# A change to a kernel

A Trainium2 kernel in raw Bass. Each change is traced through the code before it is run; then its result is given, and at the end why.

## The inputs

From the reference program:

~~~python
kernel_name = 'mk_perceiver_d1_seqx_r8_c32f46'
~~~

The reference program's inputs, by name, type and shape:

~~~text
x: float32 [128, 32, 128]
ctx_1024: float32 [128, 257, 128]
mask_Bx1x1xS2_if1: int32 [128, 1, 1, 257]
L0_xattn_Wq: float32 [128, 128]
L0_xattn_bq: float32 [128]
L0_xattn_Wk: float32 [128, 128]
L0_xattn_bk: float32 [128]
L0_xattn_Wv: float32 [128, 128]
L0_xattn_bv: float32 [128]
L0_xattn_Wo: float32 [128, 128]
L0_xattn_bo: float32 [128]
L0_attn_W_qkv: float32 [128, 384]
L0_attn_b_qkv: float32 [384]
L0_attn_W_out: float32 [128, 128]
L0_attn_b_out: float32 [128]
L0_ffn_router_w: float32 [4, 128, 4]
L0_ffn_router_b: float32 [4, 4]
L0_ffn_ln_g: float32 [4, 4, 128]
L0_ffn_ln_b: float32 [4, 4, 128]
L0_ffn_w1: float32 [4, 4, 128, 512]
L0_ffn_b1: float32 [4, 4, 512]
L0_ffn_w2: float32 [4, 4, 512, 128]
L0_ffn_b2: float32 [4, 4, 128]
~~~

## The kernel

This version passes the check below. Parts that the changes do not touch are left out, as marked.

~~~python
import struct
from contextlib import ExitStack
import concourse.bass as bass
from concourse import mybir
F32 = mybir.dt.float32
F16 = mybir.dt.float16
I32 = mybir.dt.int32
ALU = mybir.AluOpType
ACT = mybir.ActivationFunctionType
AX = mybir.AxisListType
P = 128
D = 128
H = 16
DH = D // H
G = 4
GH = H // G
GD = GH * DH
SQ = 32
# ... lines 19 to 22 left out
def wait(eng, sem, value):
    if not isinstance(value, int) or value > 0:
        eng.wait_ge(sem, value)
# ... lines 26 to 42 left out
RSTD_STEPS = 12
def inverse_deviation(dve, seed, rstd, work, tmp, var, done, base):
    newton(dve, rstd, work, tmp, done, emit_rstd(dve, seed, rstd, work, var, done, base))
    dve.wait_ge(done, base + RSTD_STEPS)
def build(nc, x, ctx, mask, Wq, bq, Wk, bk, Wv, bv, Wo, bo, W_qkv, b_qkv, W_out, b_out,
          router_w, router_b, ln_g, ln_b, w1, b1, w2, b2, out):
    B, _, _ = x.shape
    SK = ctx.shape[1]
    KM = SK - 1
    KC = KM // P
    T = B * SQ
    NT = T // P
    PB = P // SQ
# ... lines 56 to 61 left out
    with ExitStack() as whole:
        def sb(scope, name, shape, dt):
            return scope.enter_context(nc.sbuf_tensor(name, shape, dt))
        def sem(name):
            return whole.enter_context(nc.semaphore(name))
        pair = [whole.enter_context(nc.psum_tensor(f"pair{i}", [P, 1024], F32)) for i in range(4)]
        bank = [pair[i // 2][:, 512 * (i % 2):512 * (i % 2) + 512] for i in range(8)]
        xs = sb(whole, "xs", [P, NT, D], F32)
        ident = sb(whole, "ident", [P, P], F32)
        ident16 = sb(whole, "ident16", [P, P], F16)
        seed = sb(whole, "seed", [P, 2, NT], I32)
# ... lines 73 to 79 left out
        CW = 16 * (4 + 2 * GH)
        boutR = sb(whole, "boutR", [P, D], F32)
        st2 = sb(whole, "st2", [P, NT, 6], F32)
        c_w, c_st = sem("c_w"), sem("c_st")
        PARTS = 3
        NROW = PARTS * GD
        NB4 = 4 * PB
        mv2 = sb(whole, "mv2", [P, NT, 2], F32)
        rs2, rw2, rt2, nb2 = (sb(whole, f"rs2_{i}", [P, NT], F32) for i in range(4))
        xm = sb(whole, "xm", [P, 4, D], F32)
        xmT = sb(whole, "xmT", [P, 4 * P], F32)
# ... lines 91 to 97 stand in the diff
        k2_d = nc.dram_tensor("k2_parts_dram", [2, G, GD, PARTS, 4 * P], F16, kind="Internal").ap()
        v2_d = nc.dram_tensor("v2_dram", [2, NB4, SQ, D], F32, kind="Internal").ap()
        c_ln, c_xm = sem("c_ln"), sem("c_xm")
        c_xT, c_xTc, c_pq, c_pv = sem("c_xT"), sem("c_xTc"), sem("c_pq"), sem("c_pv")
        c_hi, c_lo, c_vn = sem("c_hi"), sem("c_lo"), sem("c_vn")
# ... lines 103 to 107 left out
        def blocks_first(t):
            return t.rearrange("p (b q) -> p q b", q=SQ)
# ... lines 110 to 124 left out
        def place_queries_keys(sp, m2):
            rows = DH * PARTS
# ... lines 127 to 137 left out
        KROW, SROW = NROW + 1, NROW + 2
# ... lines 139 to 221 left out
        RB, TB = pair[0], pair[1]
        WB, OB, MB = bank[4:6], bank[6], bank[7]
        OW = 2 * H * DE
        LB = OB[:, OW:OW + G * PB]
# ... lines 226 to 911 left out
        L, E, _, F = w1.shape
        FC = F // P
        LE = L * E
        SHIFT = 2
        w1p = sb(whole, "w1p", [P, LE + SHIFT, 2, F], F16)
        w2p = sb(whole, "w2p", [P, LE + SHIFT, 2, FC, D], F16)
        w1f = w1p[:, :, :, :].rearrange("p x s f -> p (x s f)").bitcast(F32).rearrange("p (x f) -> p x f", f=F)
        w2f = w2p[:, :, :, :, :].rearrange("p x s c h -> p (x s c h)").bitcast(F32).rearrange("p (x f) -> p x f", f=F)
        rwf = sb(whole, "rwf", [P, L, E], F32)
        rows = sb(whole, "rows", [P, P], F32)
# ... lines 922 to 927 stand in the diff
            qkh = [qkh[0], [sb(S, f"qkh1{k}", [P, 4 * P], F16) for k in range(2)]]
            qkl = [qkl[0], [sb(S, f"qkl1{k}", [P, 4 * P], F16) for k in range(2)]]
            vn = [vn[0], sb(S, "vn1", [P, 4, D], F32)]
            Q2 = [Q2[0], sb(S, "Q2_1", [NROW, G, GH, SQ, NB4], F16)]
            K2 = [K2[0], sb(S, "K2_1", [NROW, G, 4 * P], F16)]
            V2 = [V2[0], sb(S, "V2_1", [P, NB4, G, GD], F32)]
            dif = [sb(S, f"dif{i}", [P, PB, G, SQ], F32) for i in range(2)]
            mx2 = [sb(S, f"mx2_{i}", [P, PB, G], F32) for i in range(2)]
            sm2 = [sb(S, f"sm2_{i}", [P, PB, G], F32) for i in range(4)]
            rc2 = [sb(S, f"rc2_{i}", [P, PB, G], F32) for i in range(4)]
            pr = [sb(S, f"pr{i}", [P, PB, G, SQ], F32) for i in range(4)]
            pT = [sb(S, f"pT{i}", [P, PB * P], F32) for i in range(2)]
# ... lines 940 to 945 stand in the diff
            c_tr, c_trc, c_o, c_oc, c_on, c_oT, c_y, c_yr = (sem("c_tr"), sem("c_trc"), sem("c_o"), sem("c_oc"),
                                                             sem("c_on"), sem("c_oT"), sem("c_y"), sem("c_yr"))
            WRN = 16 * 2 * PARTS
            class Step:
                def __init__(self, it, c):
                    self.it, self.c, self.s = it, c, 2 * it + c
                def block(self, k):
                    b = Tokens4(self.it, self.c + k)
                    return b if not isinstance(b.n, int) or 0 <= b.n < NBLK else None
                def fresh(self, k):
                    b = self.block(k)
                    return b if b and not (isinstance(b.n, int) and b.n == 0) else None
# ... lines 958 to 979 left out
            with nc.Block() as block:
                @block.sync
                def _(sp):
                    sp.wait_ge(c_pool, 1)
                    sp.dma_start(rows[0:LE, :], ln_g.rearrange("l e h -> (l e) h")).then_inc(e_row, 16)
                    sp.dma_start(rows[32:32 + LE, :], ln_b.rearrange("l e h -> (l e) h")).then_inc(e_row, 16)
                    sp.dma_start(rows[64:64 + LE * FC, :], b1.rearrange("l e (c f) -> (l e c) f", f=P)).then_inc(e_row, 16)
                    sp.dma_start(rwf[:, :, :], router_w.rearrange("l h e -> h l e")).then_inc(e_small, 16)
                    sp.dma_start(rbR[:, :, :].rearrange("p l e -> p (l e)"),
                                 router_b.rearrange("(a l) e -> a (l e)", a=1).broadcast_to((P, LE))).then_inc(e_small, 16)
                    for r in (0, 32):
                        sp.dma_start(b2f[r:r + LE, :], b2.rearrange("l e h -> (l e) h")).then_inc(e_small, 16)
                    w1_rows = w1.rearrange("l e h f -> h (l e) f")
                    w2_rows = w2.rearrange("l e (c f) h -> f (l e c) h", f=P)
                    def step(st):
                        f, new = st.block(2), st.fresh(2)
                        v = st.fresh(1)
                        if v:
                            wait(sp, c_o, 4 * (v.n - 1))
                            sp.wait_ge(c_pool, 3)
                            sp.wait_ge(c_vw[v.m2], 16 * (v.d2 + 1))
                            place_values(sp, v.m2)
                        if new:
                            for k in range(2):
                                write_queries_keys(sp, f.n, f.d2, f.m2, k)
                            write_values(sp, f.n, f.m2)
                            sp.wait_ge(c_pool, 3)
                            sp.wait_ge(c_wr[f.m2], WRN * (f.d2 + 1))
                            wait(sp, c_s, 4 * f.n - 4)
                            place_queries_keys(sp, f.m2)
                        if f:
                            n = LE // NBLK
                            own = bass.ds(n * f.n + SHIFT, n)
                            sp.dma_start(w1f[:, own, :], w1_rows[:, bass.ds(n * f.n, n), :]).then_inc(e_w, 16)
                            sp.dma_start(w2f[:, own, :].rearrange("p x (c h) -> p (x c) h", c=FC),
                                         w2_rows[:, bass.ds(FC * n * f.n, FC * n), :]).then_inc(e_w, 16)
                    blocks(step)(sp)
                    sp.wait_ge(e_row, 48)
                    sp.wait_ge(e_small, 64)
                    sp.wait_ge(e_w, 16 * 2 * NBLK)
# ... lines 1020 to 1025 stand in the diff
                    def step(st):
                        f = st.block(2)
                        for w in range(4):
                            sc, nm, tr, pv, ot, y = side_by_side(st, w)
                            if f and w == 0:
                                pool.wait_ge(c_wm, 3)
                                wait(pool, c_on, GH * (4 * st.s - 1))
                                pool.wait_ge(c_xm, 4 * f.n + 4)
                                blk = bass.ds(4 * f.n, 4)
                                pool.tensor_tensor(xs[:, blk, :], xs[:, blk, :], boutR[:, :].unsqueeze(1).broadcast_to((P, 4, D)),
                                                   ALU.add).then_inc(c_bias, 1)
                            if pv is not None:
                                i, r = (w + 1) % 2, (w - 1) % 4
                                pool.wait_ge(c_rc, pv + 1)
                                pool.wait_ge(c_oc, pv + 1)
                                pool.wait_ge(c_bias, f.n + 1 if f else NBLK)
                                wait(pool, c_oT, pv - 1)
                                for h in range(GH):
                                    own = slice(SQ * h, SQ * (h + 1))
                                    pool.tensor_tensor(on2[i][own, :, :, :], of[i][own, :, :, h, :],
# ... lines 1046 to 1051 stand in the diff
                    def step(st):
# ... lines 1053 to 1058 stand in the diff
                            if f and w in (1, 2):
                                k = w - 1
                                act.wait_ge(c_pq, 2 * f.n + w)
                                wait(act, c_wr[f.m2], WRN * f.d2)
# ... lines 1063 to 1066 left out
                                act.activation(out, src, ACT.Identity, bias=bqk_c[:, k:k + 1]).then_inc(c_hi, 1)
                            if f and w == 3:
                                act.wait_ge(c_pv, f.n + 1)
                                wait(act, c_vw[f.m2], 16 * f.d2)
                                act.activation(vn[f.m2][:, :, :], bank[0][:, :].rearrange("p (t c) -> p t c", t=4),
                                               ACT.Copy).then_inc(c_vn, 1)
                            if w == 3 and st.block(3):
# ... lines 1074 to 1077 left out
                                for k in range(4):
                                    t = bass.ds(4 * b.n + k, 1)
                                    act.activation(xm[:, k, :], xs[:, t, :].rearrange("p a c -> p (a c)"), ACT.Identity,
                                                   scale=rs2[:, t], bias=nb2[:, t]).then_inc(c_xm, 1)
# ... lines 1082 to 1091 left out
                            if sc is not None:
                                i = (w + 2) % 4
                                act.wait_ge(c_dif, sc + 1)
                                wait(act, c_tr, sc - 3)
                                act.activation(pr[i][:, :, :, :], dif[w % 2][:, :, :, :], ACT.Exp).then_inc(c_exp, 1)
                    blocks(step)(act)
                @block.vector
                def _(dve):
                    def prepare():
                        dve.wait_ge(c_st, NT)
                        dve.bn_aggr(mv2[:, NT - 1, :], st2[:, NT - 1, :]).then_inc(c_ln, 1)
                        dve.wait_ge(c_ln, NT + RSTD_STEPS + 1)
# ... lines 1104 to 1113 stand in the diff
                                dve.wait_ge(c_s, sc + 1)
                                dve.tensor_reduce(mx2[i][:, :, :], sv, AX.X, ALU.max).then_inc(c_mx, 1)
                                dve.wait_ge(c_mx, sc + 1)
                                wait(dve, c_exp, sc - 1)
                                dve.tensor_tensor(dif[i][:, :, :, :], sv, mx2[i][:, :, :].unsqueeze(3).broadcast_to((P, PB, G, SQ)),
                                                  ALU.subtract).then_inc(c_dif, 1)
# ... lines 1120 to 1133 left out
                            if ot is not None:
                                dve.wait_ge(c_on, GH * (ot + 1))
                                wait(dve, c_y, ot - 1)
                                dve.transpose(out=oT2[w % 2][:, :, :].rearrange("p b q -> p (b q)"),
                                              in_=on2[w % 2][:, :, :, :].rearrange("p b g d -> p (b g d)")).then_inc(c_oT, 1)
                            if y is not None:
                                dve.wait_ge(c_y, y + 1)
                                dve.wait_ge(c_bias, (st.block(0) if w == 3 else st.block(-1)).n + 1)
                                dve.tensor_tensor(xs[:, bass.ds(y, 1), :], bank[7][:, 0:D].unsqueeze(1),
                                                  xs[:, bass.ds(y, 1), :], ALU.add).then_inc(c_yr, 1)
                                dve.wait_ge(c_yr, y + 1)
# ... lines 1145 to 1156 stand in the diff
                                if w == 2:
                                    pe.wait_ge(c_qk[m], 16 * (GH + 1) * (bl.d2 + 1))
                                wait(pe, c_dif, sc - 1)
                                t = (w + 2) % 4
                                for b in range(PB):
                                    for g in range(G):
                                        last = pe.matmul(bank[2 + w % 2][:, (b * G + g) * SQ:(b * G + g + 1) * SQ],
                                                         Q2[m][:, g, :, :, t * PB + b].rearrange("k h q -> k (h q)"),
                                                         K2[m][:, g, (t * PB + b) * SQ:(t * PB + b + 1) * SQ], start=True, stop=True)
                                last.then_inc(c_s, 1)
                            if f and w == 0:
                                wait(pe, c_vn, f.n)
                                pe.wait_ge(c_xm, 4 * f.n + 4)
                                for k in range(4):
                                    last = pe.transpose(bank[0][:, k * P:(k + 1) * P], xm[:, k, :], ident[:, :])
# ... lines 1172 to 1176 left out
                            if f and w == 3:
                                for k in range(4):
                                    last = pe.matmul(bank[0][:, k * D:(k + 1) * D], xmT[:, k * P:(k + 1) * P], Wqkv[:, 2 * D:E3],
                                                     start=True, stop=True)
                                last.then_inc(c_pv, 1)
                            if tr is not None:
                                pe.wait_ge(c_exp, tr + 1)
                                wait(pe, c_trc, tr - 1)
                                for b in range(PB):
                                    last = pe.transpose(bank[4 + w % 2][:, b * P:(b + 1) * P],
# ... lines 1187 to 1193 left out
                            if pv is not None:
                                bl = st.block((w - 1) // 4)
# ... lines 1196 to 1199 left out
                                wait(pe, c_oc, pv)
                                t = (w - 1) % 4
                                for b in range(PB):
                                    last = pe.matmul(bank[6][:, b * P:(b + 1) * P],
                                                     pT[(w + 1) % 2][:, b * P:(b + 1) * P],
# ... lines 1205 to 1328 stand in the diff
            mv4 = [sb(S, f"mv4_{i}", [P, 4, 2], F32) for i in range(2)]
            rs4 = [sb(S, f"rs4_{i}", [P, 4], F32) for i in range(2)]
            rw4 = [sb(S, f"rw4_{i}", [P, 4], F32) for i in range(2)]
            rt4, sd4 = (sb(S, f"rt4_{i}", [P, 4], F32) for i in range(2))
# ... lines 1333 to 1335 left out
            lg, lc, sL, z, th, sel, sel2, rank = (sb(S, n, [P, 4, E], F32)
# ... lines 1337 to 1339 left out
            gt, ge = (sb(S, n, [P, 4, E, E], F32) for n in ("gt", "ge"))
# ... lines 1341 to 1348 left out
            LNS = 8 + RSTD_STEPS
# ... lines 1350 to 1353 left out
            RSTEPS = 14
# ... lines 1355 to 1408 left out
            with nc.Block() as block:
                @block.sync
                def _(sp):
                    for b in range(NBLK):
                        sp.wait_ge(d_acc, ACC0 + 4 * E * (LAST + b + 1))
                        sp.dma_start(out_tiles[:, 4 * b:4 * b + 4, :], hs[:, 4 * b:4 * b + 4, :]).then_inc(o_out, 16)
                    sp.wait_ge(o_out, 16 * NBLK)
                @block.gpsimd
                def _(pool):
                    def unit(u, v, f, third, e, final):
                        if u:
                            h = FC // 2
                            pool.wait_ge(d_hi, 2 * u.n + 1)
                            wait(pool, d_y, u.n - 1)
                            pool.tensor_tensor(gl[u.m2][:, 0:h, :], gf[u.m2][:, 0:h, :], gh[u.m2][:, 0:h, :],
                                               ALU.subtract).then_inc(d_loP, 1)
                    steps(pool, unit)
                @block.scalar
                def _(act):
                    def unit(u, v, f, third, e, final):
                        if u:
                            for c in range(FC):
                                act.wait_ge(d_h, FC * u.n + c + 1)
                                if c == 0:
                                    wait(act, d_loP, u.n - 1)
                                    wait(act, d_loD, u.n - 1)
                                act.activation(gf[u.m2][:, c, :], hb[c][:, :], ACT.Gelu, scale=1.0 / WS,
                                               bias=b1c[:, u.step.expert(u.e), c]).then_inc(d_g, 1)
                                if c % 2 == 1:
                                    wait(act, d_y, u.n - 1)
                                    act.wait_ge(d_g, FC * u.n + c + 1)
                                    act.activation(gh[u.m2][:, c - 1:c + 1, :], gf[u.m2][:, c - 1:c + 1, :],
                                                   ACT.Copy).then_inc(d_hi, 1)
                        if f and e == 1:
                            act.wait_ge(d_xT, f.n + 1)
                            wait(act, d_h, FC * E * (f.n - 1))
                            act.activation(xh[f.m2][:, :], tbk[:, :], ACT.Copy).then_inc(d_xh, 1)
# ... lines 1446 to 1451 stand in the diff
                    def deviations(f):
                        base = LNS * f.n
                        mv, rs, rw = mv4[f.m2], rs4[f.m2], rw4[f.m2]
                        dve.wait_ge(d_acc, 4 * E * f.n + 4 * E)
                        for k in range(4):
                            dve.bn_stats(st4[:, k, :], hs[:, f.tile(k), :].rearrange("p a c -> p (a c)")).then_inc(d_ln, 1)
                        dve.wait_ge(d_ln, base + 4)
                        dve.memset(turn[:, :], 0.0)
                        for k in range(4):
                            dve.bn_aggr(mv[:, k, :], st4[:, k, :]).then_inc(d_ln, 1)
                        dve.wait_ge(d_ln, base + 8)
                        inverse_deviation(dve, seed, rs[:, :], rw[:, :], rt4[:, :], mv[:, :, 1], d_ln, base + 8)
                    def normalise(f, final):
                        mv, rs = mv4[f.m2], rs4[f.m2]
                        dve.wait_ge(d_ln, LNS * f.n + LNS)
                        wait(dve, d_xT, f.n)
                        for k in range(4):
                            dve.tensor_scalar(xc[:, k, :], hs[:, f.tile(k), :].rearrange("p a c -> p (a c)"),
                                              mv[:, k, 0:1], rs[:, k:k + 1], ALU.subtract, ALU.mult).then_inc(d_x, 1)
                        if final:
# ... lines 1472 to 1477 stand in the diff
                        wait(dve, d_y, u.n - 1)
                        dve.scalar_tensor_tensor(gl[u.m2][:, h:FC, :], gf[u.m2][:, h:FC, :], 1.0, gh[u.m2][:, h:FC, :],
                                                 ALU.mult, ALU.subtract).then_inc(d_loD, 1)
                    def combine(v, final):
                        dve.wait_ge(d_y, v.n + 1)
                        dve.wait_ge(d_acc, 4 * v.n + ACC0)
                        dve.wait_ge(d_comb, v.step.n + 1)
                        if final and v.e == 0:
                            due = v.step.n - LAST + 2
                            dve.wait_ge(d_sum, min(due, NBLK) if isinstance(due, int) else due)
                        for k in range(4):
                            t = hs[:, v.step.tile(k), :].rearrange("p a c -> p (a c)")
                            dve.scalar_tensor_tensor(t, yb[v.m2][:, k * D:(k + 1) * D], comb[v.step.m2][:, k, v.e:v.e + 1],
                                                     t, ALU.mult, ALU.add).then_inc(d_acc, 1)
                    def route(f):
                        base = RSTEPS * f.n
# ... lines 1494 to 1496 left out
                        own = lambda t: t[:, :, :].unsqueeze(3).broadcast_to((P, 4, E, E))
# ... lines 1498 to 1515 left out
                        dve.tensor_reduce(rank[:, :, :], gt[:, :, :, :], AX.X, ALU.add).then_inc(d_r, 1)
                        dve.wait_ge(d_r, base + 10)
                        dve.tensor_scalar(sel[:, :, :], rank[:, :, :], 1.5, None, ALU.is_lt).then_inc(d_r, 1)
                        dve.wait_ge(d_r, base + 11)
                        dve.tensor_tensor(sL[:, :, :], sel[:, :, :], lg[:, :, :], ALU.mult).then_inc(d_r, 1)
                        dve.wait_ge(d_r, base + 12)
                        dve.tensor_reduce(top[:, :], sL[:, :, :], AX.X, ALU.add).then_inc(d_r, 1)
                        dve.wait_ge(d_r, base + 13)
                        dve.scalar_tensor_tensor(z[:, :, :], wide(top[:, :]), -0.5, lg[:, :, :], ALU.mult, ALU.add).then_inc(d_r, 1)
                    def unit(u, v, f, third, e, final):
                        if f and e == 0:
# ... lines 1527 to 1539 stand in the diff
                            combine(v, final)
                        if f and e == 3:
                            dve.tensor_scalar(sel2[:, :, :], sel[:, :, :], 0.5 / WS, None, ALU.mult).then_inc(d_comb2, 1)
                            dve.wait_ge(d_comb2, f.n + 1)
                            dve.wait_ge(d_th, f.n + 1)
                            dve.scalar_tensor_tensor(comb[f.m2][:, :, :], th[:, :, :], 1.0, sel2[:, :, :],
                                                     ALU.add, ALU.mult).then_inc(d_comb, 1)
                    steps(dve, unit, low_weights, lead=True)
                @block.tensor
                def _(pe):
                    def hidden(u):
# ... lines 1551 to 1553 left out
                        for c in range(FC):
                            wait(pe, d_g, FC * (u.n - 1) + c + 1)
                            for k, part in enumerate((0, 0, 1)):
                                last = pe.matmul(hb[c][:, :], w1p[:, u.step.expert(u.e), part, c * P:(c + 1) * P].rearrange("p a f -> p (a f)"),
                                                 x[k][u.step.m2][:, :], start=(k == 0), stop=(k == 2))
                            last.then_inc(d_h, 1)
                    def outputs(v):
                        wait(pe, d_acc, 4 * v.n + (ACC0 - 4))
                        le = v.step.expert(v.e)
# ... lines 1563 to 1565 left out
                        for c in range(FC):
# ... lines 1567 to 1570 left out
                            for t in range(4):
                                for k, part in enumerate((0, 1, 0)):
                                    g = (gh, gh, gl)[k][v.m2]
                                    last = pe.matmul(yb[v.m2][:, t * D:(t + 1) * D], g[:, c, t * P:(t + 1) * P],
# ... lines 1575 to 1577 left out
                    def unit(u, v, f, third, e, final):
                        if u:
                            hidden(u)
                        if f and e == 1:
                            pe.wait_ge(d_x, 4 * f.n + 4)
                            wait(pe, d_xl, f.n)
                            for k in range(4):
                                last = pe.transpose(tbk[:, k * P:(k + 1) * P], xc[:, k, :], ident[:, :])
# ... lines 1586 to 1621 left out
~~~

## The check

Each version is built for the chip and then run in the instruction-level simulator with its race detector on. The run must end, and the outputs must be finite and agree with the reference within bounds. A version can fail by a data race, a semaphore race, a deadlock, NaN or inf, wrong values, a read of memory that it has not written, or a refusal by the build. The simulator fills memory that was never written with NaN and refuses most reads of bytes that still belong to an earlier tile. The race detector takes semaphore waits and drains, with what follows from them, as order. Queue order serves between TensorE's matmuls and transposes, except in the row-tile case below; on another engine it does not order a compute instruction's write after an earlier compute instruction's read, whatever the distance. It also counts as data races, when nothing orders them, two engines on one PSUM bank and 32-partition quadrant, reads included; two matmuls from different row tiles of one tiling mode into one bank and quadrant; and two Pool instructions in which different Q7 cores both read or both write the same 16 partitions, the cores being counted from each operand's start partition. A wait on an engine's compute instruction covers its earlier compute instructions. Most reads of SBUF or PSUM bytes last written under another tensor's name are refused, padding included.

## Change 1, to the kernel above

~~~diff
--- before.py
+++ after.py
@@ -91,7 +91,8 @@
         qkh = [[sb(whole, f"qkh0{k}", [P, 4 * P], F16) for k in range(2)]]
         qkl = [[sb(whole, f"qkl0{k}", [P, 4 * P], F16) for k in range(2)]]
         vn = [sb(whole, "vn0", [P, 4, D], F32)]
-        Q2 = [sb(whole, "Q2_0", [NROW, G, GH, SQ, NB4], F16)]
+        hs = sb(whole, "hs", [P, NT, D], F32)
+        Q2 = [hs[0:NROW, :, :].rearrange("p t c -> p (t c)").bitcast(F16).rearrange("p (g h q b) -> p g h q b", g=G, h=GH, q=SQ)]
         K2 = [sb(whole, "K2_0", [NROW, G, 4 * P], F16)]
         V2 = [sb(whole, "V2_0", [P, NB4, G, GD], F32)]
         q2_d = nc.dram_tensor("q2_parts_dram", [2, G, GD, PARTS, 4 * P], F16, kind="Internal").ap()
@@ -922,6 +923,45 @@
         b2f = sb(whole, "b2f", [P, D], F32)
         rbR = sb(whole, "rbR", [P, L, E], F32)
         e_row, e_small, e_w = sem("e_row"), sem("e_small"), sem("e_w")
+        NSTEP = L * (NT // 4)
+        WS = 64.0
+        rwp = sb(whole, "rwp", [P, 2, L, E], F16)
+        b2p = sb(whole, "b2p", [P, D], F16)
+        pick = sb(whole, "pick", [P, LE, P], F16)
+        b1c = sb(whole, "b1c", [P, LE, FC], F32)
+        srw = sb(whole, "srw", [P, L, E], F32)
+        lower = sb(whole, "lower", [P, E, E], F32)
+        gain = sb(whole, "gain", [P, LE], F32)
+        e_h1, e_h2, e_lo1, e_lo2 = sem("e_h1"), sem("e_h2"), sem("e_lo1"), sem("e_lo2")
+        def high_weights(act, le):
+            x, own = bass.ds(le, 1), bass.ds(le + SHIFT, 1)
+            wait(act, e_lo1, le - SHIFT + 1)
+            act.activation(w1p[:, x, 0, :].rearrange("p a f -> p (a f)"), w1f[:, own, :].rearrange("p a f -> p (a f)"),
+                           ACT.Copy, scale=gain[:, x]).then_inc(e_h1, 1)
+            wait(act, e_lo2, le - SHIFT + 1)
+            act.activation(w2p[:, x, 0, :, :].rearrange("p a c h -> p (a c h)"), w2f[:, own, :].rearrange("p a f -> p (a f)"),
+                           ACT.Copy, scale=WS).then_inc(e_h2, 1)
+        def low_weights(dve, le):
+            x, own = bass.ds(le, 1), bass.ds(le + SHIFT, 1)
+            dve.wait_ge(e_h1, le + 1)
+            dve.scalar_tensor_tensor(w1p[:, x, 1, :].rearrange("p a f -> p (a f)"), w1f[:, own, :].rearrange("p a f -> p (a f)"),
+                                     gain[:, x], w1p[:, x, 0, :].rearrange("p a f -> p (a f)"),
+                                     ALU.mult, ALU.subtract).then_inc(e_lo1, 1)
+            dve.wait_ge(e_h2, le + 1)
+            dve.scalar_tensor_tensor(w2p[:, x, 1, :, :].rearrange("p a c h -> p (a c h)"), w2f[:, own, :].rearrange("p a f -> p (a f)"),
+                                     WS, w2p[:, x, 0, :, :].rearrange("p a c h -> p (a c h)"),
+                                     ALU.mult, ALU.subtract).then_inc(e_lo2, 1)
+        nb3 = sb(whole, "nb3", [P, NT], F32)
+        mv3 = sb(whole, "mv3", [P, NT, 2], F32)
+        rs3, rw3, rt3 = (sb(whole, f"rs3_{i}", [P, NT], F32) for i in range(3))
+        HEAD, FIRST_HS = 24, 8
+        e_fill, e_pick = sem("e_fill"), sem("e_pick")
+        e_T, e_cols, e_gain, e_b1, e_srw = sem("e_T"), sem("e_cols"), sem("e_gain"), sem("e_b1"), sem("e_srw")
+        e_rwh, e_b2, e_ln = sem("e_rwh"), sem("e_b2"), sem("e_ln")
+        d_acc = sem("d_acc")
+        def attended(act, t):
+            act.activation(hs[:, t, :], xs[:, t, :], ACT.Identity, scale=rs3[:, t:t + 1],
+                           bias=nb3[:, t:t + 1]).then_inc(d_acc, E)
         with ExitStack() as S:
             E3 = 3 * D
             NBLK = NT // 4
@@ -940,6 +980,12 @@
             of = [sb(S, f"of{i}", [P, PB, G, GH, DH], F32) for i in range(2)]
             on2 = [sb(S, f"on2_{i}", [P, PB, G, DH], F32) for i in range(2)]
             oT2 = [sb(S, f"oT2_{i}", [P, PB, SQ], F32) for i in range(2)]
+            b2t = sb(S, "b2t", [P, D], F16)
+            ones32 = sb(S, "ones32", [P, P], F32)
+            cols = sb(S, "cols", [P, P], F32)
+            lnbd = sb(S, "lnbd", [P, LE, LE], F32)
+            b1r = sb(S, "b1r", [LE, F], F32)
+            WLOAD = 16 * 2 * NBLK
             c_pool, c_bias = sem("c_pool"), sem("c_bias")
             c_s, c_mx, c_dif, c_exp, c_sum, c_rc = (sem("c_s"), sem("c_mx"), sem("c_dif"), sem("c_exp"),
                                                            sem("c_sum"), sem("c_rc"))
@@ -1020,6 +1066,13 @@
                 @block.gpsimd
                 def _(pool):
                     pool.memset(rows[:, :], 0.0).then_inc(c_pool, 1)
+                    pool.memset(ones32[:, :], 1.0).then_inc(e_fill, 1)
+                    pool.memset(lnbd[:, :, :], 0.0).then_inc(e_fill, 1)
+                    pool.memset(b2p[:, :], 0.0).then_inc(e_fill, 1)
+                    pool.memset(lower[:, :, :], 0.0).then_inc(e_fill, 1)
+                    pool.wait_ge(e_fill, 4)
+                    for e in range(1, E):
+                        pool.memset(lower[:, e, 0:e], 1.0).then_inc(e_fill, 1)
                     pool.wait_ge(c_xm, 8)
                     pool.memset(Q2[1][:, :, :, :, :].rearrange("p g h q b -> p (g h q b)").bitcast(F32), 0.0).then_inc(c_pool, 1)
                     pool.memset(V2[1][:, :, :, :], 0.0).then_inc(c_pool, 1)
@@ -1046,6 +1099,13 @@
                                                        rc2[r][own, :, :].unsqueeze(3).broadcast_to((SQ, PB, G, DH)),
                                                        ALU.mult).then_inc(c_on, 1)
                     pool.wait_ge(c_pool, 3)
+                    pool.memset(pick[:, :, :], 0.0).then_inc(e_pick, 1)
+                    for r in (0, 32):
+                        pool.wait_ge(e_pick, 1 + r // 32)
+                        pool.affine_select(out=pick[:, :, :], in_=pick[:, :, :], compare_op=ALU.not_equal, fill=1.0,
+                                           base=-r, pattern=[[-1, LE], [0, P]], channel_multiplier=1).then_inc(e_pick, 1)
+                    pool.wait_ge(e_pick, 3)
+                    pool.wait_ge(e_fill, E + 3)
                     blocks(step)(pool)
                 @block.scalar
                 def _(act):
@@ -1053,6 +1113,24 @@
                         f = st.fresh(2)
                         for w in range(4):
                             sc, nm, tr, pv, ot, y = side_by_side(st, w)
+                            at = (st.s, w) if isinstance(st.s, int) else None
+                            if at == (0, 0):
+                                act.wait_ge(e_small, 64)
+                                act.activation(rwp[:, 0, :, :], rwf[:, :, :], ACT.Copy, scale=WS).then_inc(e_rwh, 1)
+                            if at in ((6, 3), (7, 0)):
+                                act.wait_ge(e_gain, 1)
+                                act.wait_ge(e_w, WLOAD)
+                                high_weights(act, (6, 7).index(at[0]))
+                            if at == (NBLK, 1):
+                                act.wait_ge(c_s, HEAD + 4)
+                                act.wait_ge(e_ln, HEAD + RSTD_STEPS + 1)
+                                for t in range(FIRST_HS):
+                                    attended(act, t)
+                            if at in ((NBLK, 1), (NBLK, 2)):
+                                high_weights(act, 1 + w)
+                            if at == (NBLK, 3):
+                                act.wait_ge(e_b1, LE)
+                                act.activation(b1r[:, :], bank[1][0:LE, 0:F], ACT.Copy).then_inc(e_cols, 1)
                             if f and w == 0:
                                 act.wait_ge(c_xT, f.n + 1)
                                 act.activation(xmT[:, :], bank[0][:, :], ACT.Copy).then_inc(c_xTc, 1)
@@ -1104,10 +1182,42 @@
                         late = slice(EARLY, NT)
                         inverse_deviation(dve, seed, rs2[:, late], rw2[:, late], rt2[:, late], mv2[:, late, 1], c_ln, NT + RSTD_STEPS + 1)
                         dve.scalar_tensor_tensor(nb2[:, late], mv2[:, late, 0], -1.0, rs2[:, late], ALU.mult, ALU.mult).then_inc(c_ln, 1)
+                    def constants():
+                        dve.wait_ge(e_T, 1)
+                        dve.wait_ge(e_srw, 1)
+                        dve.tensor_copy(cols[:, :], bank[7][:, D:2 * D]).then_inc(e_cols, 1)
+                        dve.tensor_copy(srw[:, :, :].rearrange("p l e -> p (l e)"), bank[7][:, 2 * D:2 * D + LE]).then_inc(e_cols, 1)
+                        dve.wait_ge(e_cols, 2)
+                        dve.tensor_scalar(gain[:, :], cols[:, 0:LE], WS, None, ALU.mult).then_inc(e_gain, 1)
+                        dve.wait_ge(e_fill, E + 3)
+                        dve.tensor_copy(lnbd[:, :, :].rearrange("p x m -> p (x m)")[:, 0:LE * LE:LE + 1], cols[:, 32:32 + LE]).then_inc(e_cols, 1)
+                        low = slice(32, 32 + LE)
+                        dve.tensor_scalar(b2p[0:LE, :], b2f[0:LE, :], WS, None, ALU.mult)
+                        dve.tensor_scalar(b2t[low, :], b2f[low, :], WS, None, ALU.mult).then_inc(e_b2, 1)
+                        dve.wait_ge(e_b2, 1)
+                        dve.scalar_tensor_tensor(b2p[low, :], b2f[low, :], WS, b2t[low, :], ALU.mult, ALU.subtract)
+                        dve.wait_ge(e_rwh, 1)
+                        dve.scalar_tensor_tensor(rwp[:, 1, :, :], rwf[:, :, :], WS, rwp[:, 0, :, :], ALU.mult, ALU.subtract)
                     def step(st):
                         f = st.fresh(2)
                         for w in range(4):
                             sc, nm, tr, pv, ot, y = side_by_side(st, w)
+                            at = (st.s, w) if isinstance(st.s, int) else None
+                            if at == (0, 0):
+                                constants()
+                            if at in ((7, 2), (7, 3)):
+                                dve.wait_ge(c_st, NT + HEAD)
+                                for t in range((w - 2) * HEAD // 2, (w - 1) * HEAD // 2):
+                                    dve.bn_aggr(mv3[:, t, :], st2[:, t, :]).then_inc(e_ln, 1)
+                            if at == (NBLK, 0):
+                                a = slice(0, HEAD)
+                                dve.wait_ge(e_ln, HEAD)
+                                inverse_deviation(dve, seed, rs3[:, a], rw3[:, a], rt3[:, a], mv3[:, a, 1], e_ln, HEAD)
+                                dve.scalar_tensor_tensor(nb3[:, a], mv3[:, a, 0], -1.0, rs3[:, a], ALU.mult, ALU.mult).then_inc(e_ln, 1)
+                            if at in ((7, 3), (NBLK, 1), (NBLK, 2), (NBLK, 3)):
+                                le = w % 4 if at[0] == NBLK else 0
+                                dve.wait_ge(e_b1, le + 1)
+                                low_weights(dve, le)
                             if sc is not None:
                                 i = w % 2
                                 sv = bank[2 + i][:, :].rearrange("p (b g k) -> p b g k", b=PB, g=G)
@@ -1145,12 +1255,26 @@
                                 dve.bn_stats(st2[:, bass.ds(y, 1), :].rearrange("p a s -> p (a s)"),
                                              xs[:, bass.ds(y, 1), :].rearrange("p a c -> p (a c)")).then_inc(c_st, 1)
                     blocks(step, prepare)(dve)
+                    dve.wait_ge(e_T, 2)
+                    dve.tensor_tensor(b1c[:, :, :].rearrange("p x c -> p c x"),
+                                      bank[0][:, 0:FC * LE].rearrange("p (c x) -> p c x", c=FC),
+                                      cols[:, 64:64 + LE * FC].rearrange("p (x c) -> p c x", c=FC), ALU.add)
                 @block.tensor
                 def _(pe):
                     def step(st):
                         f = st.fresh(2)
                         for w in range(4):
                             sc, nm, tr, pv, ot, y = side_by_side(st, w)
+                            at = (st.s, w) if isinstance(st.s, int) else None
+                            if at == (0, 0):
+                                pe.wait_ge(e_row, 48)
+                                pe.wait_ge(e_small, 64)
+                                pe.wait_ge(e_fill, 1)
+                                pe.transpose(bank[7][:, D:2 * D], rows[:, :], ident[:, :]).then_inc(e_T, 1)
+                                pe.matmul(bank[7][:, 2 * D:2 * D + LE], ones32[:, :], rwf[:, :, :].rearrange("p l e -> p (l e)"),
+                                          start=True, stop=True).then_inc(e_srw, 1)
+                            if at == (0, 3):
+                                pe.wait_ge(e_cols, 3)
                             if sc is not None:
                                 bl = st.block((w + 2) // 4)
                                 m = bl.m2
@@ -1205,124 +1329,20 @@
                                                      V2[m][:, t * PB + b, :, :].rearrange("k g c -> k (g c)"),
                                                      start=True, stop=True)
                                 last.then_inc(c_o, 1)
+                            if at in BIAS1:
+                                pe.wait_ge(e_w, WLOAD)
+                                pe.wait_ge(e_cols, 3)
+                                pe.wait_ge(c_lo, 2 * NBLK)
+                                for le in range(*BIAS1[at]):
+                                    pe.matmul(bank[1][0:LE, 0:F], lnbd[:, le, :], w1f[:, le + SHIFT, :], start=(le == 0),
+                                              stop=(le == LE - 1)).then_inc(e_b1, 1)
+                    BIAS1 = {(6, 2): (0, 1), (6, 3): (1, 2), (7, 0): (2, 3), (7, 1): (3, 4), (7, 2): (4, 6), (7, 3): (6, 8),
+                             (8, 0): (8, 10), (8, 1): (10, 12), (8, 2): (12, 14), (8, 3): (14, 16)}
                     blocks(step)(pe)
-        NSTEP = L * NBLK
-        WS = 64.0
-        moe = whole.enter_context(ExitStack())
-        hs = sb(moe, "hs", [P, NT, D], F32)
-        rwp = sb(moe, "rwp", [P, 2, L, E], F16)
-        b2p = sb(moe, "b2p", [P, D], F16)
-        pick = sb(moe, "pick", [P, LE, P], F16)
-        b1c = sb(moe, "b1c", [P, LE, FC], F32)
-        srw = sb(moe, "srw", [P, L, E], F32)
-        lower = sb(moe, "lower", [P, E, E], F32)
-        gain = sb(moe, "gain", [P, LE], F32)
-        e_h1, e_h2, e_lo1, e_lo2 = sem("e_h1"), sem("e_h2"), sem("e_lo1"), sem("e_lo2")
-        def high_weights(act, le):
-            x, own = bass.ds(le, 1), bass.ds(le + SHIFT, 1)
-            wait(act, e_lo1, le - SHIFT + 1)
-            act.activation(w1p[:, x, 0, :].rearrange("p a f -> p (a f)"), w1f[:, own, :].rearrange("p a f -> p (a f)"),
-                           ACT.Copy, scale=gain[:, x]).then_inc(e_h1, 1)
-            wait(act, e_lo2, le - SHIFT + 1)
-            act.activation(w2p[:, x, 0, :, :].rearrange("p a c h -> p (a c h)"), w2f[:, own, :].rearrange("p a f -> p (a f)"),
-                           ACT.Copy, scale=WS).then_inc(e_h2, 1)
-        def low_weights(dve, le):
-            x, own = bass.ds(le, 1), bass.ds(le + SHIFT, 1)
-            dve.wait_ge(e_h1, le + 1)
-            dve.scalar_tensor_tensor(w1p[:, x, 1, :].rearrange("p a f -> p (a f)"), w1f[:, own, :].rearrange("p a f -> p (a f)"),
-                                     gain[:, x], w1p[:, x, 0, :].rearrange("p a f -> p (a f)"),
-                                     ALU.mult, ALU.subtract).then_inc(e_lo1, 1)
-            dve.wait_ge(e_h2, le + 1)
-            dve.scalar_tensor_tensor(w2p[:, x, 1, :, :].rearrange("p a c h -> p (a c h)"), w2f[:, own, :].rearrange("p a f -> p (a f)"),
-                                     WS, w2p[:, x, 0, :, :].rearrange("p a c h -> p (a c h)"),
-                                     ALU.mult, ALU.subtract).then_inc(e_lo2, 1)
-        with ExitStack() as S:
-            b2t = sb(S, "b2t", [P, D], F16)
-            ones32 = sb(S, "ones32", [P, P], F32)
-            cols = sb(S, "cols", [P, P], F32)
-            lnbd = sb(S, "lnbd", [P, LE, P], F32)
-            b1r = sb(S, "b1r", [P, F], F32)
-            nb3 = sb(S, "nb3", [P, NT], F32)
-            mv3 = sb(S, "mv3", [P, NT, 2], F32)
-            rs3, rw3, rt3 = (sb(S, f"rs3_{i}", [P, NT], F32) for i in range(3))
-            e_fill, e_pick = sem("e_fill"), sem("e_pick")
-            e_T, e_cols, e_gain, e_b1, e_srw = sem("e_T"), sem("e_cols"), sem("e_gain"), sem("e_b1"), sem("e_srw")
-            e_rwh, e_b2, e_ln = sem("e_rwh"), sem("e_b2"), sem("e_ln")
-            d_acc = sem("d_acc")
-            with nc.Block() as block:
-                @block.gpsimd
-                def _(pool):
-                    pool.memset(ones32[:, :], 1.0).then_inc(e_fill, 1)
-                    pool.memset(lnbd[:, :, :], 0.0).then_inc(e_fill, 1)
-                    pool.memset(pick[:, :, :], 0.0).then_inc(e_fill, 1)
-                    pool.memset(b2p[:, :], 0.0).then_inc(e_fill, 1)
-                    pool.memset(lower[:, :, :], 0.0).then_inc(e_fill, 1)
-                    pool.wait_ge(e_fill, 5)
-                    for e in range(1, E):
-                        pool.memset(lower[:, e, 0:e], 1.0).then_inc(e_fill, 1)
-                    for r in (0, 32):
-                        pool.affine_select(out=pick[:, :, :], in_=pick[:, :, :], compare_op=ALU.not_equal, fill=1.0,
-                                           base=-r, pattern=[[-1, LE], [0, P]], channel_multiplier=1).then_inc(e_pick, 1)
-                        pool.wait_ge(e_pick, 1 + r // 32)
-                @block.scalar
-                def _(act):
-                    act.activation(rwp[:, 0, :, :], rwf[:, :, :], ACT.Copy, scale=WS).then_inc(e_rwh, 1)
-                    act.wait_ge(e_gain, 1)
-                    for e in range(E):
-                        high_weights(act, e)
-                    act.wait_ge(e_ln, NT + RSTD_STEPS + 1)
-                    for t in range(NT // 2):
-                        act.activation(hs[:, t, :], xs[:, t, :], ACT.Identity, scale=rs3[:, t:t + 1],
-                                       bias=nb3[:, t:t + 1]).then_inc(d_acc, E)
-                @block.vector
-                def _(dve):
-                    dve.wait_ge(e_T, 1)
-                    dve.tensor_copy(cols[:, :], bank[0][:, 0:P]).then_inc(e_cols, 1)
-                    dve.wait_ge(e_cols, 1)
-                    dve.tensor_scalar(gain[:, :], cols[:, 0:LE], WS, None, ALU.mult).then_inc(e_gain, 1)
-                    dve.wait_ge(e_fill, 2)
-                    dve.tensor_copy(lnbd[:, :, :].rearrange("p x m -> p (x m)")[:, 0:LE * P:P + 1], cols[:, 32:32 + LE]).then_inc(e_cols, 1)
-                    dve.wait_ge(c_st, 2 * NT)
-                    for t in range(NT):
-                        dve.bn_aggr(mv3[:, t, :], st2[:, t, :]).then_inc(e_ln, 1)
-                    dve.wait_ge(e_ln, NT)
-                    inverse_deviation(dve, seed, rs3[:, :], rw3[:, :], rt3[:, :], mv3[:, :, 1], e_ln, NT)
-                    dve.scalar_tensor_tensor(nb3[:, :], mv3[:, :, 0], -1.0, rs3[:, :], ALU.mult, ALU.mult).then_inc(e_ln, 1)
-                    dve.wait_ge(e_fill, E + 4)
-                    dve.wait_ge(e_rwh, 1)
-                    low = slice(32, 32 + LE)
-                    dve.tensor_scalar(b2p[0:LE, :], b2f[0:LE, :], WS, None, ALU.mult)
-                    dve.tensor_scalar(b2t[low, :], b2f[low, :], WS, None, ALU.mult).then_inc(e_b2, 1)
-                    dve.wait_ge(e_b2, 1)
-                    dve.scalar_tensor_tensor(b2p[low, :], b2f[low, :], WS, b2t[low, :], ALU.mult, ALU.subtract)
-                    dve.scalar_tensor_tensor(rwp[:, 1, :, :], rwf[:, :, :], WS, rwp[:, 0, :, :], ALU.mult, ALU.subtract)
-                    dve.wait_ge(e_srw, 1)
-                    dve.tensor_copy(srw[:, :, :].rearrange("p l e -> p (l e)"), bank[1][:, 0:LE])
-                    for e in range(E):
-                        dve.wait_ge(e_b1, e + 1)
-                        low_weights(dve, e)
-                    for t in range(NT // 2, NT):
-                        dve.tensor_scalar(hs[:, t, :], xs[:, t, :], mv3[:, t, 0:1], rs3[:, t:t + 1],
-                                          ALU.subtract, ALU.mult).then_inc(d_acc, E)
-                    dve.wait_ge(e_b1, LE)
-                    dve.tensor_copy(b1r[:, :], bank[2][:, 0:F]).then_inc(e_cols, 1)
-                    dve.wait_ge(e_T, 2)
-                    dve.tensor_tensor(b1c[:, :, :].rearrange("p x c -> p c x"),
-                                      bank[3][:, :].rearrange("p (c x) -> p c x", c=FC)[:, :, 0:LE],
-                                      cols[:, 64:64 + LE * FC].rearrange("p (x c) -> p c x", c=FC), ALU.add)
-                @block.tensor
-                def _(pe):
-                    pe.transpose(bank[0][:, 0:P], rows[:, :], ident[:, :]).then_inc(e_T, 1)
-                    pe.wait_ge(e_fill, 1)
-                    pe.matmul(bank[1][:, 0:LE], ones32[:, :], rwf[:, :, :].rearrange("p l e -> p (l e)"), start=True, stop=True
-                              ).then_inc(e_srw, 1)
-                    pe.wait_ge(e_cols, 2)
-                    for le in range(LE):
-                        pe.matmul(bank[2][:, 0:F], lnbd[:, le, :], w1f[:, le + SHIFT, :], start=(le == 0),
-                                  stop=(le == LE - 1)).then_inc(e_b1, 1)
-                    pe.wait_ge(e_cols, 3)
+                    pe.wait_ge(e_cols, 4)
+                    pe.wait_ge(c_vn, NBLK)
                     for c in range(FC):
-                        last = pe.transpose(bank[3][:, c * P:(c + 1) * P], b1r[:, c * P:(c + 1) * P], ident[:, :])
+                        last = pe.transpose(bank[0][:, c * LE:(c + 1) * LE], b1r[:, c * P:(c + 1) * P], ident[0:LE, 0:LE])
                     last.then_inc(e_T, 1)
         with ExitStack() as S:
             st4 = sb(S, "st4", [P, 4, 6], F32)
@@ -1446,6 +1466,8 @@
                         if f and e == 3:
                             act.wait_ge(d_r, RSTEPS * (f.n + 1))
                             act.activation(th[:, :, :], z[:, :, :], ACT.Tanh).then_inc(d_th, 1)
+                    for t in range(FIRST_HS, HEAD):
+                        attended(act, t)
                     steps(act, unit, high_weights)
                 @block.vector
                 def _(dve):
@@ -1472,6 +1494,17 @@
                             blk = bass.ds(4 * f.block, 4)
                             dve.wait_ge(d_x, 4 * f.n + 4)
                             dve.tensor_tensor(hs[:, blk, :], hs[:, blk, :], xs[:, blk, :], ALU.add).then_inc(d_sum, 1)
+                    def attended_late():
+                        b = slice(HEAD, NT)
+                        done = HEAD + RSTD_STEPS + 1
+                        for t in range(HEAD, NT):
+                            dve.bn_aggr(mv3[:, t, :], st2[:, t, :]).then_inc(e_ln, 1)
+                        dve.wait_ge(e_ln, done + NT - HEAD)
+                        inverse_deviation(dve, seed, rs3[:, b], rw3[:, b], rt3[:, b], mv3[:, b, 1], e_ln, done + NT - HEAD)
+                        dve.wait_ge(d_acc, E * HEAD)
+                        for t in range(HEAD, NT):
+                            dve.tensor_scalar(hs[:, t, :], xs[:, t, :], mv3[:, t, 0:1], rs3[:, t:t + 1],
+                                              ALU.subtract, ALU.mult).then_inc(d_acc, E)
                     def low_half(u):
                         h = FC // 2
                         dve.wait_ge(d_hi, 2 * u.n + 2)
@@ -1527,13 +1560,16 @@
                             if not u:
                                 deviations(f)
                             normalise(f, final)
-                        if third and e == 1:
+                        if third and e == 1 and u:
                             deviations(third)
-                        if u:
-                            low_half(u)
                         if f and e == 1:
                             dve.wait_ge(d_xh, f.n + 1)
                             dve.tensor_tensor(xl[f.m2][:, :], tbk[:, :], xh[f.m2][:, :], ALU.subtract).then_inc(d_xl, 1)
+                        if third and e == 1 and not u:
+                            deviations(third)
+                            attended_late()
+                        if u:
+                            low_half(u)
                         if f and e == 2:
                             route(f)
                         if v:
~~~

### Trace

1. Hunks in order.
- 91: `hs` moves up; `Q2[0]` becomes an F16 view of `hs[0:NROW]`.
- 922: MoE constants, weight helpers, `nb3/mv3/rs3`, semaphores and `attended` move to `whole`.
- 940: `b2t, ones32, cols, lnbd, b1r` join the attention scope; `lnbd` and `b1r` shrink.
- 1020, 1046: Pool fills (`e_fill`, `e_pick`).
- 1053: ACT gains `rwp`, four `high_weights`, eight `attended`, `b1r`.
- 1104: DVE gains `constants`, statistics, four `low_weights`.
- 1145, 1205: PE uses bank 7, then bank 1, then bank 0; the separate MoE preparation block goes.
- 1446, 1472, 1527: `attended` 8..23, `attended_late` 24..31, `low_half` moved behind `xl`.

2. Sizes. `BIAS1` keys name steps 6, 7, 8 beside `NBLK`, and its ranges end at 16. `HEAD`=24 with eight late tiles gives NT=32, NBLK=8, LE=16. The removed `bank[3]` view has 512 columns in FC parts of P, so FC=4 and F=512. The units act at `e == 0..3`, with `comb` finished at 3, so E=4 and L=4. The old `range(E)` conversions were then four, and the new ones are 0, 1, 2, 3: the hand-over to `steps` stays the same.

3. Does the view fit? `Q2[0]` holds 4·4·32·16 = 8192 F16 values, 16384 bytes; a row of `hs` is 32·128·4 = 16384 bytes. NROW = 3·32 = 96 partitions from 0. Both uses carry the tensor name `hs`, so no read crosses names.

4. When may ACT overwrite the view? `attended` 0..7 runs at (8,1) after `act.wait_ge(c_s, HEAD + 4)`, 28. Scores at (s,w) are tile 4s+w+2, so 28 covers tiles 0..27, blocks 0..6. With two alternating buffers, block 6 is the last in `Q2[0]`; block 7 uses `Q2[1]`. PE waited on `c_qk` before block 6, so the placement DMAs are ordered too. The WAR closes at that wait.

5. Statistics. At (7,2) DVE waits `c_st` 56. The y tile is 4s+w-3, so (7,1) has already issued tile 26 and the count reaches 59; no self-block. `bn_aggr` raises `e_ln` to 24 in two twelves, `inverse_deviation` to 36, `nb3` to 37. ACT waits `HEAD + RSTD_STEPS + 1` = 37. This also orders DVE's earlier `xs` additions before ACT reads tiles 0..7.

6. Are these steps Python integers? Their loop is left out. Step 0 must drop `pv`=-1, and step 6 must drop block 8; `block(k)` can drop the latter only for int `n`; 7 and 8 follow. The `at` tests therefore take effect.

7. Pool. `e_fill` gets four memsets, then E-1=3 more: 7 = E+3, the value awaited. `lower` is rewritten after the wait for 4. `pick`: memset to 1, first select waits 1, second waits 2, final wait 3. All operands start at partition 0. The fills precede `c_xm` waiting, so PE's `e_fill` 1 and DVE's E+3 cannot hang on it.

8. Bank 7. At (0,0) PE writes columns 128..255 and 256..271 after rows, router weights and `ones32` are ready. DVE waits both `e_T` and `e_srw`, then copies to `cols` and `srw` (`e_cols` 1, 2), and `lnbd` makes 3. The first y is tile 0 at (0,3), and PE waits `e_cols` 3 there before it. Could that wait cycle? DVE's `lnbd` needs only Pool's fills, PE's (0,0) work and its own counts. `rwp` comes from ACT (0,0), which needs only `e_small`. No cycle.

9. Bias product. `lnbd` is [P,16,16] and slice `0:LE * LE:LE + 1` has stride 17: sixteen diagonal entries. Each matmul adds row `le` into bank 1, partitions 0..15, with `start` on le 0 only. Before it PE waits `c_lo` 16 and `e_w` 256; eight blocks of two DMAs at 16 give exactly 256. The lines producing `c_lo` are left out, but SP and ACT count two projection pieces per block, and block 8 is not fresh. Other printed step matmuls use banks 0 and 2..7. ACT reads bank 1 after `e_b1` 16, issued by (8,3). Its increment makes `e_cols` 4, after DVE's three through PE.

10. Final transpose. Each `b1r` slice is [16,128], identity [16,16], output [128,16] at bank 0. PE waits `e_cols` 4 and `c_vn` 8, so ACT's last bank-0 read is over. DVE waits `e_T` 2 and reads one PSUM and one SBUF input, legal by the Trainium skill's PSUM page. All 64 bias entries per partition are written.

11. Packed weights share bytes: `w1p[x]` covers raw expert x-2. Does high(2) at (8,1) destroy raw 0 early? It waits `e_lo1` 1; low(0) at (7,3) first waits `e_b1` 1, so both the bias matmul and DVE have read it. High(3) at (8,2) waits low(1), at (8,1). High(0) and high(1) write only the SHIFT slots. The w2 waits mirror this. Crosswise: low(2) at (8,2) needs high(2) at (8,1), low(3) needs high(3) at (8,2), and high(2) needs DVE (8,0). Every edge goes backward in time.

12. Space. Growth in the attention scope: rwp 64, b2p 256, pick 4096, b1c 256, srw 64, lower 64, gain 64, nb3 128, mv3 256, rs/rw/rt 384, b2t 256, ones32 512, cols 512, lnbd 1024, b1r 2048: 9984 bytes. `hs` replaces an equal `Q2_0`. Printed residents, weights 73728 among them, come to roughly 191000, so about 201000 against the skill's 208 KiB, 212992. Several allocations are left out, so the total cannot be formed; a residual risk of a few KiB stays.

13. Block boundary. `b1c`, `b2p` and `rwp[:, 1]` leave without an increment. The earlier version also handed `b1c` from DVE to ACT across a Block end without an increment of its own and came through the race detector; waits that lead back to later DVE compute instructions cover it, and DVE's own `d_ln` waits in `deviations` cover `st2` 24..31 likewise.

14. MoE start. ACT writes tiles 8..23 before `steps`, bringing `d_acc` to 24·4=96. DVE's deviations for steps 0 and 1 wait 16 and 32, met by the first eight tiles. `attended_late` raises `e_ln` 37→45→57, waits `d_acc` 96, then adds its own to reach 128, so the two engines' increments never mix. Is it reached? `if not u: deviations(f)` shows a lead pass without `u`, and step 1's deviations can only come from `third` there, since later passes take step 2 on. The call therefore runs.

15. Moving `low_half(u)` behind `xl`: `xl` waits `d_xh`, which ACT issues after Gelu of u. That Gelu needs `d_loP`/`d_loD` u.n-1 and `d_y` u.n-1, all earlier units; hidden(u) likewise does not need low_half(u). PE's output for u-2 needs combines already issued by DVE. No cycle forms. `tbk` is still read by `xl` after `d_xh`.

16. No fault is found. The riskiest new access is ACT writing `hs` over `Q2[0]`, closed by `act.wait_ge(c_s, HEAD + 4)`. What remains open is the unformed space total and the left-out `c_lo` producer. The forecast is a pass.

Verdict before the run: it passes the check (chance of passing: 78 in 100).

### Result

The version passed the check. It also gave the right result on a Trainium2 chip.

## Why change 1 passed

A near version failed with a data race:

~~~text
PsumBankConflict: PSUM bank conflict (core 0): DVE READ(pair3) and the earlier PE WRITE(pair3) both use PSUM bank 7, partitions 0-31, and nothing orders them: the earlier instruction is PE instruction #5890 and engine DVE is only synchronized with PE instructions through #5889.
Prior Instruction I-15473 :  PE Matmult out=[dt.float32@pair3_set+768:[[1024, 128], [1, 16]]] in=[dt.float32@rwf_set:[[16, 128], [1, 16]], dt.float32@ones32_set:[[128, 128], [1, 128]]] start_tensor_calc=True stop_tensor_calc=True tile_size=(128, 128) tile_position=(0, 0)  update:S[e_srw]++1
[cut]
~~~

From that version to this one (the hunks that bear on the fault; 4 others are left out):

~~~diff
--- before.py
+++ after.py
@@ -1185,6 +1185,6 @@
                     def constants():
                         dve.wait_ge(e_T, 1)
+                        dve.wait_ge(e_srw, 1)
                         dve.tensor_copy(cols[:, :], bank[7][:, D:2 * D]).then_inc(e_cols, 1)
-                        dve.wait_ge(e_srw, 1)
                         dve.tensor_copy(srw[:, :, :].rearrange("p l e -> p (l e)"), bank[7][:, 2 * D:2 * D + LE]).then_inc(e_cols, 1)
                         dve.wait_ge(e_cols, 2)
@@ -1266,6 +1266,6 @@
                         for w in range(4):
                             sc, nm, tr, pv, ot, y = side_by_side(st, w)
-                            last = (st.s, w) if isinstance(st.s, int) else None
-                            if last == (0, 0):
+                            at = (st.s, w) if isinstance(st.s, int) else None
+                            if at == (0, 0):
                                 pe.wait_ge(e_row, 48)
                                 pe.wait_ge(e_small, 64)
~~~

The tightest place is bank 7 at step (0, 0). PE issues two instructions into it: the transpose of `rows` into columns 128 to 255, raising `e_T`, and then the `ones32` matmul into columns 256 to 271, raising `e_srw`. DVE's first copy reads only the transposed columns, so a wait on `e_T` covers its data. It does not cover the bank: the later matmul may still be writing bank 7 while DVE reads it.

The line that keeps this right is `dve.wait_ge(e_srw, 1)`, placed before the first `tensor_copy`. The near version had it after that copy. Its message names exactly this: a DVE read of `pair3`, bank 7, against the PE matmul with `update:S[e_srw]++1`, with DVE synchronized only through the instruction before it. Disjoint columns do not help, because the rule, stated by the check and the Trainium skill's PSUM page, goes by bank and 32-partition quadrant. The rename from `last` to `at` also keeps PE's later `last = pe.matmul(...)` assignments from overwriting the step tuple before `if at in BIAS1`.

The other large reuse, `hs` over `Q2[0]`, holds through `act.wait_ge(c_s, HEAD + 4)`: 28 score tiles cover blocks 0 to 6, and block 7 uses `Q2[1]`.

The trace in hindsight. The forecast was right. Step 8 decided the place the near version broke: "DVE waits both `e_T` and `e_srw`, then copies"; it did not spell out the bank rule. Step 16 named another access as riskiest, and step 4's count for it stands.

Step 12's list, 64+256+4096+256+64+64+64+128+256+384+256+512+512+1024+2048, gives the 9984 bytes it states. No step of the trace is found false.

The result settles the space total. Step 9 rested on the left-out producer of `c_lo`, step 6 on the left-out `blocks` loop, and steps 14 and 15 on the left-out `steps`; the pass agrees with all of them.

To carry over. When two matmuls or transposes fill different columns of one PSUM bank, check that the first read by another engine waits for the last of those writes, not only for the one whose columns it reads.
